# A change to a kernel

A Trainium2 kernel in Tile for eight cores. Each change is traced through the code before it is run; then its result is given, and at the end why.

## The inputs

From the reference program:

~~~python
kernel_name = 'mk_seq_postln_d1_jaxref_r4_e8eba2'
~~~

The reference program's inputs, by name, type and shape, before any split over the cores:

~~~text
L0_attn_x: bfloat16 [1, 4096, 512]
L0_attn_Wq: bfloat16 [512, 512]
L0_attn_Wk: bfloat16 [512, 512]
L0_attn_Wv: bfloat16 [512, 512]
L0_attn_Wg: bfloat16 [512, 512]
L0_attn_Wp: bfloat16 [512, 512]
L0_ffn_W_up: bfloat16 [2048, 512]
L0_ffn_W_gate: bfloat16 [2048, 512]
L0_ffn_W_down: bfloat16 [512, 2048]
~~~

## The kernel

This version passes the check below.

~~~python
from contextlib import ExitStack
import concourse.bass as bass
import concourse.tile as tile
from concourse import mybir
from concourse.bass_isa import ReduceOp as RED
from concourse.libnrt import PhysicalAddress, get_dma_mask_from_physical, logical_to_physical_core_id
AF = mybir.ActivationFunctionType
ALU = mybir.AluOpType
AX = mybir.AxisListType
ET = mybir.EngineType
F32 = mybir.dt.float32
BF16 = mybir.dt.bfloat16
I32 = mybir.dt.int32
MESH = ("core_a", "core_b", "hbm")
GROUPS = [list(range(8))]
RMS_EPS = 1.1920928955078125e-07
LN_EPS = 1e-5
Q_EPS = 1e-8
MAGIC = float(0x5F3759DF)
def input_shard_spec():
    return {
        "L0_attn_x": (None, MESH, None),
        "L0_attn_Wg": (("core_a", "core_b"), "hbm"),
        "L0_attn_Wp": (("core_a", "core_b"), "hbm"),
        "L0_ffn_W_up": (MESH, None),
        "L0_ffn_W_gate": (MESH, None),
        "L0_ffn_W_down": (None, MESH),
    }
def kernel(tc, ins, outs):
    nc = tc.nc
    x_d = ins["L0_attn_x"]
    out_d = outs[0]
    P = 128
    H = 256
    with (
        tc.sbuf_pool(name="sb", bufs=1) as sb,
        tc.sbuf_pool(name="wk", bufs=2) as wk,
        tc.psum_pool(name="ptp", bufs=2) as ptp,
        tc.psum_pool(name="pmm", bufs=6) as pmm,
        tc.manual_schedule(engines={ET.PE, ET.Activation, ET.DVE, ET.SP, ET.Pool}),
        ExitStack() as stack,
    ):
        def S(shape, dt, name, tag=None):
            return sb.tile(shape, dt, name=name, tag=tag or name)
        def mm_tile():
            return pmm.tile([P, 512], F32, name="mm")
        def tp_tile():
            return ptp.tile([P, 1024], BF16, name="tp")
        xT = S([P, 4, 512], BF16, "xT")
        wT = {n: S([P, 4, 512], BF16, f"w{n}T") for n in "kvq"}
        gp_nat = S([P, 2, 256], BF16, "gp_nat")
        g_loc = S([P, 264], BF16, "g_loc")
        p_loc = S([P, 256], BF16, "p_loc")
        ugT = S([P, 2, 4, 256], BF16, "ugT")
        dT = S([P, 2, 512], BF16, "dT")
        x_sb = S([P, 4, 512], BF16, "x_sb")
        xv = x_d[0].rearrange("(t p) d -> p t d", p=P)
        nc.sync.dma_start(out=x_sb[:, 0:2, :], in_=xv[:, 0:2, :])
        for c in (0, H):
            nc.sync.dma_start_transpose(out=wT["k"][:, :, c : c + H], in_=ins["L0_attn_Wk"][c : c + H, :])
        nc.sync.dma_start_transpose(out=xT[:, :, H:512], in_=x_d[0][H:512, :])
        nc.sync.dma_start_transpose(out=wT["v"][:, :, 0:H], in_=ins["L0_attn_Wv"][0:H, :])
        nc.sync.dma_start(out=x_sb[:, 2:4, :], in_=xv[:, 2:4, :])
        nc.sync.dma_start_transpose(out=wT["v"][:, :, H:512], in_=ins["L0_attn_Wv"][H:512, :])
        nc.sync.dma_start_transpose(out=wT["q"][:], in_=ins["L0_attn_Wq"][:, :])
        nc.sync.dma_start_transpose(out=ugT[:, 0], in_=ins["L0_ffn_W_up"][:, :])
        nc.sync.dma_start_transpose(out=ugT[:, 1], in_=ins["L0_ffn_W_gate"][:, :])
        nc.sync.dma_start_transpose(out=dT[:], in_=ins["L0_ffn_W_down"][:, :])
        warm = S([P, 512], BF16, "warm")
        nc.vector.memset(warm[:], 0.0)
        tiny = S([P, 1], F32, "tiny")
        nc.vector.memset(tiny[:], 1.0)
        tiny4 = S([P, 4], BF16, "tiny4")
        tiny2 = S([P, 1], F32, "tiny2")
        nc.vector.memset(tiny2[:], 1.0)
        eps = S([P, 1], F32, "eps")
        nc.vector.memset(eps[:], LN_EPS)
        eps4 = S([P, 1], F32, "eps4")
        nc.vector.memset(eps4[:], 4.0 * LN_EPS)
        nc.scalar.activation(out=tiny[:], in_=tiny[:], func=AF.Silu)
        ident = S([P, P], BF16, "ident")
        nc.gpsimd.memset(ident[:], 1.0)
        nc.gpsimd.affine_select(out=ident[:], in_=ident[:], compare_op=ALU.is_equal, fill=0.0, base=0, pattern=[[1, P]], channel_multiplier=-1)
        ones = S([P, P], BF16, "ones")
        nc.vector.memset(ones[:], 1.0)
        cmask = S([P, 3 * P], BF16, "cmask")
        g_all = S([P, 8, 264], BF16, "g_all")
        p_all = S([P, 8, 2, P], BF16, "p_all")
        ug_loc = [S([P, 1024], BF16, f"ug_loc{i}") for i in range(2)]
        ug_all = [S([P, 8, 1024], BF16, f"ug_all{i}") for i in range(2)]
        dn_loc = S([P, 1024], BF16, "dn_loc")
        dn_all = S([P, 8, 1024], BF16, "dn_all")
        kv_loc = S([P, 2048], BF16, "kv_loc")
        kv_rcv = S([P, 2048], BF16, "kv_rcv")
        pf_loc = S([P, 2048], BF16, "pf_loc")
        pf_rcv = S([P, 2048], BF16, "pf_rcv")
        o_loc = [S([P, 512], BF16, f"o_loc{t}") for t in range(4)]
        o_rcv = [S([P, 7, 512], BF16, f"o_rcv{t}") for t in range(4)]
        nc.gpsimd.memset(cmask[:], 1.0)
        for b in (0, 2):
            nc.gpsimd.affine_select(out=cmask[:, b * P : (b + 1) * P], in_=cmask[:, b * P : (b + 1) * P], compare_op=ALU.is_ge, fill=0.0, base=0, pattern=[[1, P]], channel_multiplier=-1)
        nc.gpsimd.memset(pf_loc[:, 0:H], 0.0)
        def ln_mv(parts, mv=None):
            if mv is None:
                mv = wk.tile([P, 2], F32, name="mv")[:]
            st = wk.tile([P, len(parts), 6], F32, name="st", tag=f"st{len(parts)}")
            for j, z in enumerate(parts):
                nc.vector.bn_stats(out=st[:, j, :], in_=z)
            nc.vector.bn_aggr(out=mv, in_=st[:].rearrange("p a b -> p (a b)"))
            return mv
        def ln_rstd(mv, e):
            y = wk.tile([P, 1], F32, name="y")
            nc.scalar.activation(out=y[:], in_=mv[:, 1:2], func=AF.Abs_reciprocal_sqrt, bias=e[:])
            return y[:]
        def ln_nmr(mv, y):
            nb = wk.tile([P, 1], F32, name="nb")
            nc.vector.scalar_tensor_tensor(out=nb[:], in0=mv[:, 0:1], scalar=-1.0, in1=y, op0=ALU.mult, op1=ALU.mult)
            return nb
        def ln_dve(out, z, mv, y):
            nc.vector.tensor_scalar(out=out, in0=z, scalar1=mv[:, 0:1], scalar2=y, op0=ALU.subtract, op1=ALU.mult)
        def ln_act(out, z, nb, y):
            nc.scalar.activation(out=out, in_=z, func=AF.Identity, scale=y, bias=nb[:])
        def rsqrt2(y, var, e, t):
            w = wk.tile([P, 2], F32, name="rs_t")
            nc.vector.tensor_scalar(out=t, in0=var, scalar1=e, scalar2=None, op0=ALU.add)
            nc.vector.tensor_scalar(out=y.bitcast(I32), in0=t.bitcast(I32), scalar1=-0.5, scalar2=MAGIC, op0=ALU.mult, op1=ALU.add)
            for _ in range(2):
                nc.vector.tensor_tensor(out=w[:], in0=y, in1=y, op=ALU.mult)
                nc.vector.scalar_tensor_tensor(out=w[:], in0=w[:], scalar=-0.5, in1=t, op0=ALU.mult, op1=ALU.mult)
                nc.vector.scalar_tensor_tensor(out=y, in0=w[:], scalar=1.5, in1=y, op0=ALU.add, op1=ALU.mult)
        def tr4(dst_tile, srcs):
            for i, s in enumerate(srcs):
                nc.tensor.transpose(dst_tile[:, i * P : (i + 1) * P], s, ident[:])
        def evac(eng, out, in_):
            if eng == "a":
                nc.scalar.copy(out=out, in_=in_)
            else:
                nc.vector.tensor_copy(out=out, in_=in_)
        wps = mm_tile()
        def warm_up(n):
            for _ in range(n):
                nc.tensor.matmul(wps[:], lhsT=warm[:, 0:P], rhs=warm[:], start=True, stop=True)
        warm_up(5)
        ss = S([P, 4], F32, "ss")
        msq = S([P, 4], F32, "msq")
        rx = S([P, 4], F32, "rx")
        k_sb = S([P, 4, 512], BF16, "k_sb")
        v_sb = S([P, 4, 512], BF16, "v_sb")
        def x_sq(t):
            junk = wk.tile([P, 512], BF16, name="junk")
            nc.scalar.activation(out=junk[:], in_=x_sb[:, t, :], func=AF.Square, scale=512.0**-0.5, accum_out=ss[:, t : t + 1])
        def x_bn(t):
            st = wk.tile([P, 6], F32, name="st_x")
            mv = wk.tile([P, 2], F32, name="mv_x")
            nc.vector.bn_stats(out=st[:], in_=x_sb[:, t, :])
            nc.vector.bn_aggr(out=mv[:], in_=st[:])
            nc.vector.scalar_tensor_tensor(out=ss[:, t : t + 1], in0=mv[:, 0:1], scalar=mv[:, 0:1], in1=mv[:, 1:2], op0=ALU.mult, op1=ALU.add)
        def x_r(h):
            c = slice(2 * h, 2 * h + 2)
            rsqrt2(rx[:, c], ss[:, c], RMS_EPS, msq[:, c])
        dg = S([P, 512], BF16, "dg")
        rb = S([P, 512], BF16, "rb")
        xnT = S([P, 4, 512], BF16, "xnT")
        def x_rb(h):
            c = slice(h * H, (h + 1) * H)
            for t in (2 * h, 2 * h + 1):
                nc.vector.tensor_scalar(out=dg[:, t * P : (t + 1) * P], in0=ident[:], scalar1=rx[:, t : t + 1], scalar2=None, op0=ALU.mult)
            nc.gpsimd.partition_all_reduce(rb[:, c], dg[:, c], P, RED.add)
        def x_mul(h):
            c = slice(h * H, (h + 1) * H)
            for kd in range(4):
                nc.vector.tensor_tensor(out=xnT[:, kd, c], in0=xT[:, kd, c], in1=rb[:, c], op=ALU.mult)
        def silu(dst, t, ps):
            nc.scalar.activation(out=dst[:, t, :], in_=ps[:], func=AF.Silu, scale=rx[:, t : t + 1])
        def x_tr(t, n):
            for k in range(0, 4, n):
                tp = mm_tile()[:].bitcast(BF16) if t else tp_tile()
                for i in range(n):
                    nc.tensor.transpose(tp[:, i * P : (i + 1) * P], x_sb[:, t, (k + i) * P : (k + i + 1) * P], ident[:])
                nc.vector.tensor_copy(out=xT[:, k : k + n, t * P : (t + 1) * P], in_=tp[:, 0 : n * P].rearrange("p (k n) -> p k n", k=n))
        x_sq(0)
        x_sq(1)
        x_tr(0, 2)
        x_tr(1, 4)
        kp = [mm_tile() for _ in range(4)]
        def proj(nm, ps, t, lo, hi):
            for kd in range(4):
                nc.tensor.matmul(ps[:, lo:hi], lhsT=xT[:, kd, t * P : (t + 1) * P], rhs=wT[nm][:, kd, lo:hi], start=kd == 0, stop=kd == 3)
        for c in (0, H):
            for t in (0, 1):
                proj("k", kp[t], t, c, c + H)
        x_r(0)
        x_rb(0)
        for t in (2, 3):
            proj("k", kp[t], t, 0, 512)
        for t in (0, 1):
            silu(k_sb, t, kp[t])
        for i, n in enumerate("gp"):
            nc.scalar.dma_start(out=gp_nat[:, i, :], in_=ins[f"L0_attn_W{n}"][:, :])
        x_sq(2)
        x_bn(3)
        x_mul(0)
        x_r(1)
        x_rb(1)
        x_mul(1)
        vp = [mm_tile() for _ in range(4)]
        for t, c in ((0, 0), (1, 0), (2, 0), (0, H), (1, H), (3, 0), (2, H), (3, H)):
            proj("v", vp[t], t, c, c + H)
        for t in (0, 1):
            silu(v_sb, t, vp[t])
        for t in (2, 3):
            silu(k_sb, t, kp[t])
        for t in (2, 3):
            silu(v_sb, t, vp[t])
        kT = S([P, 4, 4, P], BF16, "kT", tag="wkT")
        nc.sync.dma_start_transpose(out=kT[:].rearrange("p t k n -> p (t k) n"), in_=k_sb[:].rearrange("p t d -> p (t d)"))
        gtp = tp_tile()
        tr4(gtp, [gp_nat[:, i, k * P : (k + 1) * P] for i in range(2) for k in range(2)])
        kva = S([P, 2048], BF16, "kva")
        def kv_half(h):
            for kd in range(4):
                ps = mm_tile()
                for t in (2 * h, 2 * h + 1):
                    nc.tensor.matmul(ps[:], lhsT=k_sb[:, t, kd * P : (kd + 1) * P], rhs=v_sb[:, t, :], start=t == 2 * h, stop=t == 2 * h + 1)
                sl = slice(kd * 512, (kd + 1) * 512)
                if h == 0:
                    nc.scalar.copy(out=kva[:, sl], in_=ps[:])
                else:
                    nc.vector.tensor_tensor(out=kv_loc[:, sl], in0=ps[:], in1=kva[:, sl], op=ALU.add)
        asum = S([P, 3], F32, "asum")
        junk_w = S([P, 2, 1024], BF16, "junk_w", tag="pf2")
        def abs_sum(i, w, on_act):
            out = asum[:, i : i + 1]
            w = w.rearrange("p a b -> p (a b)")
            if on_act:
                nc.scalar.activation(out=junk_w[:, i - 1], in_=w, func=AF.Abs, accum_out=out)
            else:
                nc.vector.tensor_reduce(out=out, in_=w, axis=AX.X, op=ALU.add, apply_absolute_value=True)
        nc.vector.memset(g_loc[:, 262:264], 0.0)
        nc.vector.tensor_copy(out=g_loc[:, 0:256], in_=gtp[:, 0:256])
        nc.vector.tensor_copy(out=p_loc[:], in_=gtp[:, 256:512])
        cc = stack.enter_context(tc.collective(
            replica_groups=GROUPS,
            shared_outs=[g_all[:], p_all[:], ug_all[0][:], ug_all[1][:], dn_all[:], kv_rcv[:], pf_rcv[:], *[o[:] for o in o_rcv]],
            sems=11,
        ))
        sem = list(cc.sems)
        def bcast(dst, src, s, **kw):
            inc = cc.remote_dma_broadcast_einops(dst, src, remote_sem=sem[s], **kw)
            cc.wait_inc(sem[s], inc, acquire=[dst])
        kv_half(0)
        kv_half(1)
        abs_sum(0, ugT[:, 0], False)
        abs_sum(1, ugT[:, 1], True)
        abs_sum(2, dT[:], True)
        bcast(kv_rcv[:], kv_loc[:], 1, rearrange="R p (S f) -> S p (R f)", sizes={"S": 8})
        nc.vector.tensor_copy(out=g_loc[:, 256:259], in_=asum[:])
        nc.vector.tensor_tensor(out=g_loc[:, 259:262], in0=asum[:], in1=g_loc[:, 256:259], op=ALU.subtract)
        bcast(g_all[:], g_loc[:], 0, repeat="R p f -> S p R f")
        p_inc = cc.remote_dma_broadcast_einops(p_all[:].rearrange("p r k o -> p r (k o)"), p_loc[:], remote_sem=sem[2], repeat="R p f -> S p R f")
        nc.gpsimd.tensor_scalar(out=tiny2[:], in0=tiny2[:], scalar1=1.0, scalar2=None, op0=ALU.mult)
        def tern(eng, dst, src, i):
            pos = wk.tile([P, 4, P], BF16, name="pos", tag=f"pos{eng is nc.gpsimd}")
            neg = wk.tile([P, 4, P], BF16, name="neg", tag=f"neg{eng is nc.gpsimd}")
            eng.tensor_scalar(out=pos[:], in0=src, scalar1=thr[:, i : i + 1], scalar2=None, op0=ALU.is_gt)
            eng.tensor_scalar(out=neg[:], in0=src, scalar1=nthr[:, i : i + 1], scalar2=None, op0=ALU.is_lt)
            eng.tensor_tensor(out=dst, in0=pos[:], in1=neg[:], op=ALU.subtract)
        qT = S([P, 4, 512], BF16, "qT")
        tg = S([P, 4, 512], BF16, "tg")
        def proj_t(i, ot):
            ps = mm_tile()
            for kd in range(4):
                w = wT["q"][:, kd, ot * P : (ot + 1) * P] if i == 0 else g_all[:, 2 * ot + kd // 2, (kd % 2) * P : (kd % 2 + 1) * P]
                nc.tensor.matmul(ps[:], lhsT=w, rhs=xnT[:, kd, :], start=kd == 0, stop=kd == 3)
            if i == 0:
                nc.scalar.activation(out=qT[:, ot, :], in_=ps[:], func=AF.Silu)
            else:
                nc.scalar.activation(out=tg[:, ot, :], in_=ps[:], func=AF.Tanh, scale=0.5)
        for ot in range(4):
            proj_t(0, ot)
        sps = [mm_tile(), mm_tile()]
        for kds in ((0, 1, 2), (3,)):
            for h in range(2):
                b = h * H
                for kd in kds:
                    nc.tensor.matmul(sps[h][:, 0:H], lhsT=kT[:, 2 * h, kd, :], rhs=qT[:, kd, b : b + H], start=kd == 0, stop=False)
                    nc.tensor.matmul(sps[h][:, H : H + P], lhsT=kT[:, 2 * h + 1, kd, :], rhs=qT[:, kd, b + P : b + H], start=False, stop=kd == 3)
        sh1 = S([P, 8, H], BF16, "sh1", tag="og0")
        sh2 = S([P, 8, H], BF16, "sh2", tag="wvT")
        kr = kv_rcv[:].rearrange("p (r f) -> p r f", r=8)
        pl = pf_loc[:].rearrange("p (r f) -> p r f", r=8)
        nc.vector.tensor_copy(out=sh1[:, 0], in_=kr[:, 0])
        nc.vector.tensor_tensor(out=sh1[:, 1:7], in0=kr[:, 1:7], in1=kr[:, 0:6], op=ALU.add)
        nc.vector.tensor_copy(out=pl[:, 1:3], in_=sh1[:, 0:2])
        nc.vector.tensor_tensor(out=sh2[:, 2:7], in0=sh1[:, 2:7], in1=sh1[:, 0:5], op=ALU.add)
        nc.vector.tensor_copy(out=pl[:, 3:5], in_=sh2[:, 2:4])
        nc.vector.tensor_tensor(out=pl[:, 5:6], in0=sh2[:, 4:5], in1=kr[:, 0:1], op=ALU.add)
        nc.vector.tensor_tensor(out=pl[:, 6:7], in0=sh2[:, 5:6], in1=sh1[:, 1:2], op=ALU.add)
        nc.vector.tensor_tensor(out=pl[:, 7:8], in0=sh2[:, 6:7], in1=sh2[:, 2:3], op=ALU.add)
        pf_inc = cc.remote_dma_broadcast_einops(pf_rcv[:], pf_loc[:], remote_sem=sem[2], rearrange="R p (S f) -> S p (R f)", sizes={"S": 8})
        cc.wait_inc(sem[2], p_inc + pf_inc, acquire=[pf_rcv[:], p_all[:]])
        sT = []
        for h in range(2):
            s = S([P, 3 * P], BF16, f"sT{h}")
            nc.vector.tensor_tensor(out=s[:], in0=sps[h][:, 0 : 3 * P], in1=cmask[:], op=ALU.mult)
            sT.append(s)
        for ot in range(3):
            proj_t(1, ot)
        sbp = mm_tile()
        nc.tensor.matmul(sbp[:, 0:48], lhsT=ones[:], rhs=g_all[:, :, 256:262], start=True, stop=True)
        ssw = S([P, 3], F32, "ssw")
        nc.vector.tensor_reduce(out=ssw[:], in_=sbp[:, 0:48].rearrange("p (r h c) -> p c r h", r=8, c=3), axis=AX.XY, op=ALU.add)
        scl = S([P, 3], F32, "scl")
        thr = S([P, 3], F32, "thr")
        nthr = S([P, 3], F32, "nthr")
        sgd = S([P, 1], F32, "sgd")
        nc.vector.tensor_scalar(out=scl[:], in0=ssw[:], scalar1=1.0 / 1048576.0, scalar2=Q_EPS, op0=ALU.mult, op1=ALU.add)
        nc.vector.tensor_scalar(out=thr[:], in0=scl[:], scalar1=0.5, scalar2=None, op0=ALU.mult)
        nc.vector.tensor_scalar(out=nthr[:], in0=scl[:], scalar1=-0.5, scalar2=None, op0=ALU.mult)
        nc.vector.tensor_tensor(out=sgd[:], in0=scl[:, 1:2], in1=scl[:, 2:3], op=ALU.mult)
        def ug_tern(eng, et):
            for i in range(2):
                tern(eng, ug_loc[et][:, i * 512 : (i + 1) * 512].rearrange("p (k e) -> p k e", k=4), ugT[:, i, :, et * P : (et + 1) * P], i)
            bcast(ug_all[et][:], ug_loc[et][:], 3 + et, repeat="R p f -> S p R f")
        ug_tern(nc.vector, 0)
        ug_tern(nc.gpsimd, 1)
        proj_t(1, 3)
        nc.scalar.activation(out=tiny[:], in_=tiny[:], func=AF.Abs_reciprocal_sqrt)
        og = S([P, 4, 512], BF16, "og", tag="kv_loc")
        pf2 = S([P, 2048], BF16, "pf2")
        po = {}
        def pv(h, *prs, e2s=(0, 1)):
            for pr in prs:
                if e2s[0] == 0:
                    po[h, pr] = mm_tile()
                ps = po[h, pr]
                for e2 in e2s:
                    et = 2 * pr + e2
                    c = e2 * H
                    nc.tensor.matmul(ps[:, c : c + H], lhsT=v_sb[:, 2 * h, et * P : (et + 1) * P], rhs=sT[h][:, 0:H], start=e2 == 0, stop=False)
                    nc.tensor.matmul(ps[:, c + P : c + H], lhsT=v_sb[:, 2 * h + 1, et * P : (et + 1) * P], rhs=sT[h][:, H : H + P], start=False, stop=False)
        def inter(h, pr):
            st = (pf_rcv, pf2)[h]
            ps = po[h, pr]
            for e2 in range(2):
                et = 2 * pr + e2
                c = e2 * H
                for kd in range(4):
                    nc.tensor.matmul(ps[:, c : c + H], lhsT=st[:, kd * 512 + et * P : kd * 512 + (et + 1) * P], rhs=qT[:, kd, h * H : (h + 1) * H], start=False, stop=e2 == 1 and kd == 3)
        def gate(h, pr):
            nc.vector.scalar_tensor_tensor(
                out=og[:, 2 * pr : 2 * pr + 2, h * H : (h + 1) * H],
                in0=tg[:, 2 * pr : 2 * pr + 2, h * H : (h + 1) * H],
                scalar=1.0,
                in1=po[h, pr][:].rearrange("p (e n) -> p e n", e=2),
                op0=ALU.add,
                op1=ALU.mult,
            )
        x1 = S([P, 4, 512], BF16, "x1")
        x1T = S([P, 4, 512], BF16, "x1T")
        zp = [None] * 4
        def out_proj(t, *ets):
            if 0 in ets:
                zp[t] = mm_tile()
            for et in ets:
                nc.tensor.matmul(zp[t][:], lhsT=og[:, et, t * P : (t + 1) * P], rhs=p_all[:, et // 2 :: 2, et % 2, :], start=et == 0, stop=et == 3)
        def resid(t, z=None):
            if z is None:
                z = wk.tile([P, 512], F32, name="z")[:]
            nc.vector.scalar_tensor_tensor(out=z, in0=x_sb[:, t, :], scalar=2.0, in1=zp[t][:], op0=ALU.mult, op1=ALU.add)
            return z
        def x1_tr(t, eng):
            tp = tp_tile()
            tr4(tp, [x1[:, t, kd * P : (kd + 1) * P] for kd in range(4)])
            evac(eng, x1T[:, :, t * P : (t + 1) * P], tp[:, 0:512].rearrange("p (k n) -> p k n", k=4))
        pv(0, 0, 1)
        for pr in range(2):
            inter(0, pr)
            gate(0, pr)
            c = slice(0, 512) if pr == 0 else slice(512, 2048)
            nc.vector.tensor_tensor(out=pf2[:, c], in0=pf_rcv[:, c], in1=kva[:, c], op=ALU.add)
        pv(1, 0)
        pv(1, 1, e2s=(0,))
        out_proj(0, 0, 1, 2, 3)
        out_proj(1, 0, 1, 2, 3)
        z0 = resid(0)
        mv0 = ln_mv([z0])
        y0 = ln_rstd(mv0, eps4)
        z1 = resid(1)
        nb0 = ln_nmr(mv0, y0)
        ln_act(x1[:, 0, :], z0, nb0, y0)
        pv(1, 1, e2s=(1,))
        inter(1, 0)
        gate(1, 0)
        mv1 = ln_mv([z1])
        y1 = ln_rstd(mv1, eps4)
        inter(1, 1)
        gate(1, 1)
        nb1 = ln_nmr(mv1, y1)
        ln_act(x1[:, 1, :], z1, nb1, y1)
        x1_tr(0, "d")
        out_proj(2, 0, 1)
        out_proj(3, 0, 1)
        out_proj(2, 2, 3)
        out_proj(3, 2, 3)
        x1_tr(1, "a")
        z23 = S([P, 2, 512], F32, "z23", tag="k_sb")
        mv23 = wk.tile([P, 2, 2], F32, name="mv23")
        y23 = wk.tile([P, 2], F32, name="y23")
        for i in range(2):
            resid(2 + i, z23[:, i])
        for i in range(2):
            ln_mv([z23[:, i]], mv23[:, i])
        nc.scalar.activation(out=y23[:], in_=mv23[:, :, 1], func=AF.Abs_reciprocal_sqrt, bias=eps4[:])
        nc.scalar.activation(out=tiny[:], in_=tiny[:], func=AF.Silu)
        for i in range(2):
            ln_dve(x1[:, 2 + i, :], z23[:, i], mv23[:, i], y23[:, i : i + 1])
        def tiny_read(a):
            n = a.shape[-1]
            nc.gpsimd.tensor_scalar(out=tiny4[:, 0:n], in0=a, scalar1=0.0, scalar2=None, op0=ALU.mult)
        def dn_tern(et):
            tern(nc.gpsimd, dn_loc[:, et * 512 : (et + 1) * 512].rearrange("p (k e) -> p k e", k=4), dT[:, et].rearrange("p (k e) -> p k e", k=4), 2)
        hT = [S([P, 4, 512], BF16, f"hT{i}", tag=n) for i, n in enumerate(("wkT", "wvT", "xT", "xnT"))]
        def ug_tiles(n):
            pu = mm_tile()
            if n <= H:
                return pu[:, 0:n], pu[:, n : 2 * n]
            return pu[:, 0:n], mm_tile()[:, 0:n]
        def ug_mm(pp, j, lo, hi, off=0):
            R, et = j % 8, j // 8
            for i, ps in enumerate(pp):
                for kd in range(4):
                    w = (i * 4 + kd) * P
                    nc.tensor.matmul(ps[:, off : off + hi - lo], lhsT=ug_all[et][:, R, w : w + P], rhs=x1T[:, kd, lo:hi], start=kd == 0, stop=kd == 3)
        def ug_act(pp, j, lo, hi):
            n = hi - lo
            gu, pg = pp
            su = wk.tile([P, 512], BF16, name="su")
            nc.scalar.activation(out=su[:, 0:n], in_=gu, func=AF.Silu, scale=scl[:, 0:1])
            nc.vector.scalar_tensor_tensor(out=hT[j // 4][:, j % 4, lo:hi], in0=pg, scalar=sgd[:], in1=su[:, 0:n], op0=ALU.mult, op1=ALU.mult)
        def up_gate(j, lo, hi):
            pp = ug_tiles(hi - lo)
            ug_mm(pp, j, lo, hi)
            ug_act(pp, j, lo, hi)
        NA = 8
        def acc(out, a, b, op=ALU.add):
            nc.vector.tensor_tensor(out=out, in0=a, in1=b, op=op)
        PAIRS = ((4, 5), (9, 10), (12, 13))
        wsum = [S([P, 4, 2, 2, P], BF16, f"ws{i}", tag=n) for i, n in enumerate(("v_sb", "x_sb", "wqT"))]
        xsum = S([P, 4, 2, H], BF16, "xsum", tag="qT")
        def w_blk(pi, r, k):
            j = PAIRS[pi][r]
            return ug_all[j // 8][:, j % 8, :].rearrange("p (i k e) -> p i k e", i=2, k=4)[:, :, 2 * k : 2 * k + 2, :]
        def x_blk(k, h):
            return x1T[:, 2 * k : 2 * k + 2, h * H : (h + 1) * H]
        def w_sums(eng, pi):
            s = [wsum[pi][:, n] for n in range(4)]
            eng.tensor_tensor(out=s[0], in0=w_blk(pi, 1, 0), in1=w_blk(pi, 1, 1), op=ALU.add)
            eng.tensor_tensor(out=s[1], in0=s[0], in1=w_blk(pi, 0, 0), op=ALU.subtract)
            eng.tensor_tensor(out=s[2], in0=w_blk(pi, 0, 0), in1=w_blk(pi, 1, 0), op=ALU.subtract)
            eng.tensor_tensor(out=s[3], in0=w_blk(pi, 0, 1), in1=s[1], op=ALU.subtract)
        def x_sums():
            t = [xsum[:, n] for n in range(4)]
            acc(t[0], x_blk(0, 1), x_blk(0, 0), ALU.subtract)
            acc(t[1], x_blk(1, 1), t[0], ALU.subtract)
            acc(t[2], x_blk(1, 1), x_blk(0, 1), ALU.subtract)
            acc(t[3], t[1], x_blk(1, 0), ALU.subtract)
        def pair(pi, j, lo=0, hi=512):
            def prod(m):
                ps = mm_tile()
                a = {1: w_blk(pi, 0, 0), 2: w_blk(pi, 0, 1), 3: wsum[pi][:, 3], 4: w_blk(pi, 1, 1), 5: wsum[pi][:, 0], 6: wsum[pi][:, 1], 7: wsum[pi][:, 2]}[m]
                b = {1: x_blk(0, 0), 2: x_blk(1, 0), 3: x_blk(1, 1), 4: xsum[:, 3], 5: xsum[:, 0], 6: xsum[:, 1], 7: xsum[:, 2]}[m]
                for i in range(2):
                    for k in range(2):
                        nc.tensor.matmul(ps[:, i * H : (i + 1) * H], lhsT=a[:, i, k, :], rhs=b[:, k, :], start=k == 0, stop=k == 1)
                return ps[:]
            def out_a(c):
                su = wk.tile([P, 512], BF16, name="su")
                nc.scalar.activation(out=su[:, 0:H], in_=c[:, 0:H], func=AF.Silu, scale=scl[:, 0:1])
                return su
            def out_v(r, h, c, su):
                j = PAIRS[pi][r]
                nc.vector.scalar_tensor_tensor(out=hT[j // 4][:, j % 4, h * H : (h + 1) * H], in0=c[:, H:512], scalar=sgd[:], in1=su[:, 0:H], op0=ALU.mult, op1=ALU.mult)
            uu = S([P, 2, 512], F32, f"uu{pi}", tag=("kva", "kv_loc", "pf_loc")[pi])
            cx = S([P, 2, 512], F32, f"cx{pi}", tag=("pf2", "og0", "k_sb")[pi])
            u2, u3, c11, c22 = uu[:, 0], uu[:, 1], cx[:, 0], cx[:, 1]
            s1 = wk.tile([P, 512], F32, name="z")[:]
            p1 = prod(1)
            nc.scalar.copy(out=s1, in_=p1)
            p2 = prod(2)
            acc(c11, s1, p2)
            s00 = out_a(c11)
            p6 = prod(6)
            acc(u2, s1, p6)
            p5 = prod(5)
            out_v(0, 0, c11, s00)
            c12 = s1
            acc(c12, u2, p5)
            pp = ug_tiles(hi - lo)
            ug_mm(pp, j, lo, hi)
            p7 = prod(7)
            p4 = prod(4)
            p3 = prod(3)
            ug_act(pp, j, lo, hi)
            acc(u3, u2, p7)
            acc(c22, u3, p5)
            s11 = out_a(c22)
            acc(u3, u3, p4, ALU.subtract)
            s10 = out_a(u3)
            out_v(1, 1, c22, s11)
            acc(c12, c12, p3)
            s01 = out_a(c12)
            out_v(1, 0, u3, s10)
            out_v(0, 1, c12, s01)
        def a_blk(i, k, g):
            return hT[2 * (1 - k) + g][:, :, i * P : (i + 1) * P]
        sap = {}
        def a_sums_for(t, tags):
            sap[t] = [S([P, 2, 8, P], BF16, f"sa{t}_{i}", tag=n) for i, n in enumerate(tags)]
        def b_blk(k, n):
            c = (1 - k) * 512 + n * H
            return dn_all[:, :, c : c + H]
        def a_sum(eng, t, n, gs=(0, 1)):
            s = [sap[t][m // 2][:, m % 2] for m in range(4)]
            for g in gs:
                c = slice(4 * g, 4 * g + 4)
                p, q, op = ((a_blk(t + 1, 0, g), a_blk(t + 1, 1, g), ALU.add), (s[0][:, c], a_blk(t, 0, g), ALU.subtract), (a_blk(t, 0, g), a_blk(t + 1, 0, g), ALU.subtract), (a_blk(t, 1, g), s[1][:, c], ALU.subtract))[n]
                eng.tensor_tensor(out=s[n][:, c], in0=p, in1=q, op=op)
        sbm = [g_all[:, :, 0:H], p_all[:].rearrange("p r k o -> p r (k o)"), kv_rcv[:].rearrange("p (r f) -> p r f", r=8), pf_rcv[:].rearrange("p (r f) -> p r f", r=8)]
        def b_sums():
            tl = [S([P, 2, H], BF16, f"tl{i}", tag=n) for i, n in enumerate(("gp_nat", "dg"))]
            s = [tl[n // 2][:, n % 2] for n in range(4)]
            def blk(k, n):
                c = (1 - k) * 512 + n * H
                return dn_loc[:, c : c + H]
            for n, (p, q) in enumerate(((blk(0, 1), blk(0, 0)), (blk(1, 1), s[0]), (blk(1, 1), blk(0, 1)), (blk(1, 0), s[1]))):
                nc.gpsimd.tensor_tensor(out=s[n], in0=p, in1=q, op=ALU.subtract)
            tiny_read(dn_all[:, :, 0:1].rearrange("p r o -> p (r o)")[:, 0:4])
            inc = 0
            for n in (1, 0, 2, 3):
                inc += cc.remote_dma_broadcast_einops(sbm[n], s[n], remote_sem=sem[10], repeat="R p f -> S p R f")
            cc.wait_inc(sem[10], inc, acquire=sbm)
        def st_a(t, m, k):
            if m in (1, 2, 4):
                return a_blk(t + m // 4, int(m > 1), k // 4)[:, k % 4, :]
            n = {5: 0, 6: 1, 7: 2, 3: 3}[m]
            return sap[t][n // 2][:, n % 2, k]
        def st_b(m, k):
            if m in (1, 2, 3):
                return b_blk(int(m > 1), m // 3)[:, k, :]
            return sbm[{5: 0, 6: 1, 7: 2, 4: 3}[m]][:, k]
        pp = [ug_tiles(H), ug_tiles(H)]
        for c in (0, P):
            for j in (0, 1):
                ug_mm(pp[j], j, c, c + P, c)
        for j in (0, 1):
            ug_act(pp[j], j, 0, H)
        w_sums(nc.gpsimd, 0)
        dn_tern(0)
        w_sums(nc.gpsimd, 1)
        dn_tern(1)
        tiny_read(x1[:, :, 0:1].rearrange("p t o -> p (t o)"))
        bcast(dn_all[:], dn_loc[:], 5, repeat="R p f -> S p R f")
        w_sums(nc.gpsimd, 2)
        for j in (2, 3):
            up_gate(j, 0, H)
        x1_tr(2, "d")
        x1_tr(3, "a")
        x_sums()
        up_gate(6, 0, H)
        up_gate(7, 0, H)
        pair(0, 8)
        up_gate(0, H, 512)
        up_gate(1, H, 512)
        pair(1, 11)
        up_gate(2, H, 512)
        pair(2, 3, H)
        up_gate(14, 0, 512)
        up_gate(15, 0, 512)
        b_sums()
        a_sums_for(0, ("x_sb", "wqT"))
        for n in (0, 1, 3, 2):
            a_sum(nc.gpsimd, 0, n, (0,))
        a_sum(nc.vector, 0, 0, (1,))
        up_gate(6, H, 512)
        a_sum(nc.vector, 0, 1, (1,))
        up_gate(7, H, 512)
        a_sum(nc.vector, 0, 3, (1,))
        a_sum(nc.vector, 0, 2, (1,))
        a_sums_for(2, ("kv_loc", "pf_loc"))
        def prod(t, m):
            ps = mm_tile()
            for k in range(8):
                nc.tensor.matmul(ps[:, 0:H], lhsT=st_a(t, m, k), rhs=st_b(m, k), start=k == 0, stop=k == 7)
            return ps[:, 0:H]
        ov = out_d[0].rearrange("(r t p) d -> t p r d", r=8, p=P)
        def send(t):
            s = sem[6 + t]
            if t == 3:
                nc.scalar.dma_start(out=ov[t][:, 0, :], in_=o_loc[t][:])
            for arm in tc.SwitchCoreId([ET.Pool, ET.SP], n=512):
                rank = arm.logical % 8
                phys = [logical_to_physical_core_id(arm.logical - rank + r, node_id_4=arm.node_id_4, trn_type="TRN2") for r in range(8)]
                masks = [get_dma_mask_from_physical(phys[r], phys[0]) for r in range(8)]
                if rank == 0:
                    if t < 3:
                        nc.sync.dma_start(out=ov[t][:, 0, :], in_=o_loc[t][:])
                    cc.wait_inc(s, sum(m.bit_count() for m in masks[1:]), acquire=[o_rcv[t][:]])
                    nc.sync.dma_start(out=ov[t][:, 1:8, :], in_=o_rcv[t][:])
                else:
                    to = PhysicalAddress.from_phys(phys[0], node_id=arm.node_id_4)
                    cc.remote_dma(o_rcv[t][:, rank - 1, :], o_loc[t][:], remote_sem=s, pid=to.pnc, routing_id=to.rid, dma_engine_mask=masks[rank])
        V, G = nc.vector, nc.gpsimd
        zz = [S([P, 2, 512], F32, "z01", tag="qT"), S([P, 2, 512], F32, "z23b", tag="k_sb")]
        def quads(t):
            z = zz[t // 2]
            uw = S([P, 5, H], F32, f"uw{t}", tag="og0")
            return (z[:, 0, 0:H], z[:, 0, H:512], z[:, 1, 0:H], z[:, 1, H:512]) + tuple(uw[:, i] for i in range(5))
        def plus_x1(o, p, t, c):
            G.tensor_tensor(out=o, in0=p, in1=x1[:, t, c * H : (c + 1) * H], op=ALU.add)
        def stat(st, n, z):
            nc.vector.bn_stats(out=st[:, n, :], in_=z)
        def aggr(st):
            mv = wk.tile([P, 2], F32, name="mv")
            nc.vector.bn_aggr(out=mv[:], in_=st[:].rearrange("p a b -> p (a b)"))
            return mv[:]
        za1, za2, zb1, zb2, s1, u2, v12, v21, v22 = quads(0)
        st0 = wk.tile([P, 1, 6], F32, name="st0")
        st1 = wk.tile([P, 2, 6], F32, name="st1b")
        p1 = prod(0, 1)
        nc.scalar.copy(out=s1, in_=p1)
        nc.scalar.activation(out=tiny[:], in_=tiny[:], func=AF.Abs_reciprocal_sqrt)
        plus_x1(za1, s1, 0, 0)
        a_sum(G, 2, 2, (0,))
        a_sum(V, 2, 0)
        p2 = prod(0, 2)
        acc(za1, za1, p2)
        a_sum(V, 2, 1, (0,))
        p6 = prod(0, 6)
        acc(u2, s1, p6)
        plus_x1(v12, u2, 0, 1)
        plus_x1(v22, u2, 1, 1)
        plus_x1(v21, u2, 1, 0)
        a_sum(G, 2, 2, (1,))
        a_sum(V, 2, 1, (1,))
        a_sum(V, 2, 3, (0,))
        p5 = prod(0, 5)
        acc(za2, v12, p5)
        a_sum(V, 2, 3, (1,))
        p3 = prod(0, 3)
        acc(za2, za2, p3)
        stat(st0, 0, zz[0][:, 0])
        acc(zb2, v22, p5)
        mv = aggr(st0)
        y = ln_rstd(mv, eps)
        p7 = prod(0, 7)
        acc(zb2, zb2, p7)
        ln_dve(o_loc[0][:], zz[0][:, 0], mv, y)
        send(0)
        acc(zb1, v21, p7)
        stat(st1, 1, zb2)
        p4 = prod(0, 4)
        acc(zb1, zb1, p4)
        stat(st1, 0, zb1)
        mv1 = aggr(st1)
        zo1 = zz[0][:, 1]
        za1, za2, zb1, zb2, s1, u2, v12, v21, v22 = quads(2)
        st2 = wk.tile([P, 3, 6], F32, name="st2b")
        st3 = wk.tile([P, 2, 6], F32, name="st3b")
        p1 = prod(2, 1)
        nc.scalar.copy(out=s1, in_=p1)
        plus_x1(za1, s1, 2, 0)
        y1 = ln_rstd(mv1, eps)
        p2 = prod(2, 2)
        acc(za1, za1, p2)
        nb1 = ln_nmr(mv1, y1)
        ln_act(o_loc[1][:], zo1, nb1, y1)
        send(1)
        stat(st2, 0, za1)
        p6 = prod(2, 6)
        acc(u2, s1, p6)
        acc(v12, u2, x1[:, 2, H:512])
        plus_x1(v22, u2, 3, 1)
        plus_x1(v21, u2, 3, 0)
        p5 = prod(2, 5)
        acc(za2, v12, p5)
        qh = wk.tile([P, H], BF16, name="qh")
        acc(qh[:], v22, p5)
        G.tensor_tensor(out=zb1, in0=v21, in1=qh[:], op=ALU.subtract)
        Q = H // 2
        p3 = [mm_tile()[:, 0:Q] for _ in range(2)]
        for n in range(2):
            c = slice(n * Q, (n + 1) * Q)
            for k in range(8):
                nc.tensor.matmul(p3[n], lhsT=st_a(2, 3, k), rhs=st_b(3, k)[:, c], start=k == 0, stop=k == 7)
            acc(za2[:, c], za2[:, c], p3[n])
        for n in range(2):
            stat(st2, 1 + n, za2[:, n * Q : (n + 1) * Q])
        mv = aggr(st2)
        y = ln_rstd(mv, eps)
        zb2 = mm_tile()[:, 0:H]
        for k in range(8):
            nc.tensor.matmul(zb2, lhsT=st_a(2, 7, k), rhs=st_b(7, k), start=k == 0, stop=False)
        nc.tensor.matmul(zb2, lhsT=ident[:], rhs=qh[:], start=False, stop=True)
        ln_dve(o_loc[2][:], zz[1][:, 0], mv, y)
        send(2)
        zh = wk.tile([P, H], BF16, name="zh")
        acc(zh[:], zb1, zb2)
        p4 = mm_tile()[:, 0:H]
        for k in range(8):
            nc.tensor.matmul(p4, lhsT=st_a(2, 4, k), rhs=st_b(4, k), start=k == 0, stop=False)
        nc.tensor.matmul(p4, lhsT=ident[:], rhs=zh[:], start=False, stop=True)
        stat(st3, 0, zb2)
        stat(st3, 1, p4)
        mv = aggr(st3)
        zd = wk.tile([P, H], F32, name="zd")
        nc.vector.tensor_scalar(out=zd[:], in0=zb2, scalar1=mv[:, 0:1], scalar2=None, op0=ALU.subtract)
        y = ln_rstd(mv, eps)
        nc.scalar.activation(out=o_loc[3][:, H:512], in_=zd[:], func=AF.Copy, scale=y)
        ln_dve(o_loc[3][:, 0:H], p4, mv, y)
        send(3)
~~~

## The check

Each version is built for the chip and then run in the instruction-level simulator with its race detector on. The run must end, and the outputs must be finite and agree with the reference within bounds. A version can fail by a data race, a semaphore race, a deadlock, NaN or inf, wrong values, a read of memory that it has not written, or a refusal by the build. The simulator fills memory that was never written with NaN and refuses most reads of bytes that still belong to an earlier tile. Tile gives a tile its slot at its first write; tiles of one tag take their slots in the order in which the code first writes them, while other ready work may be reordered; a deadlock over slots is found when the kernel is built. The race detector takes semaphore waits and drains, with what follows from them, as order. Queue order serves between TensorE's matmuls and transposes, except in the row-tile case below; on another engine it does not order a compute instruction's write after an earlier compute instruction's read, whatever the distance. It also counts as data races, when nothing orders them, two engines on one PSUM bank and 32-partition quadrant, reads included; two matmuls from different row tiles of one tiling mode into one bank and quadrant; and two Pool instructions in which different Q7 cores both read or both write the same 16 partitions, the cores being counted from each operand's start partition. A wait on an engine's compute instruction covers its earlier compute instructions. Most reads of SBUF or PSUM bytes last written under another tensor's name are refused, padding included.

## Change 1, to the kernel above

~~~diff
--- before.py
+++ after.py
@@ -437,7 +437,13 @@
             gu, pg = pp
             su = wk.tile([P, 512], BF16, name="su")
             nc.scalar.activation(out=su[:, 0:n], in_=gu, func=AF.Silu, scale=scl[:, 0:1])
-            nc.vector.scalar_tensor_tensor(out=hT[j // 4][:, j % 4, lo:hi], in0=pg, scalar=sgd[:], in1=su[:, 0:n], op0=ALU.mult, op1=ALU.mult)
+            h = hT[j // 4][:, j % 4, lo:hi]
+            if hi == 512:
+                sg = wk.tile([P, 512], BF16, name="sg")
+                nc.scalar.activation(out=sg[:, 0:n], in_=pg, func=AF.Copy, scale=sgd[:])
+                nc.vector.tensor_tensor(out=h, in0=sg[:, 0:n], in1=su[:, 0:n], op=ALU.mult)
+            else:
+                nc.vector.scalar_tensor_tensor(out=h, in0=pg, scalar=sgd[:], in1=su[:, 0:n], op0=ALU.mult, op1=ALU.mult)
         def up_gate(j, lo, hi):
             pp = ug_tiles(hi - lo)
             ug_mm(pp, j, lo, hi)
@@ -578,6 +584,7 @@
         up_gate(14, 0, 512)
         up_gate(15, 0, 512)
         b_sums()
+        a_sums_for(2, ("kv_loc", "pf_loc"))
         a_sums_for(0, ("x_sb", "wqT"))
         for n in (0, 1, 3, 2):
             a_sum(nc.gpsimd, 0, n, (0,))
@@ -586,8 +593,9 @@
         a_sum(nc.vector, 0, 1, (1,))
         up_gate(7, H, 512)
         a_sum(nc.vector, 0, 3, (1,))
+        for n in (0, 1, 3, 2):
+            a_sum(nc.gpsimd, 2, n, (0,))
         a_sum(nc.vector, 0, 2, (1,))
-        a_sums_for(2, ("kv_loc", "pf_loc"))
         def prod(t, m):
             ps = mm_tile()
             for k in range(8):
@@ -631,11 +639,9 @@
         nc.scalar.copy(out=s1, in_=p1)
         nc.scalar.activation(out=tiny[:], in_=tiny[:], func=AF.Abs_reciprocal_sqrt)
         plus_x1(za1, s1, 0, 0)
-        a_sum(G, 2, 2, (0,))
-        a_sum(V, 2, 0)
+        a_sum(V, 2, 0, (1,))
         p2 = prod(0, 2)
         acc(za1, za1, p2)
-        a_sum(V, 2, 1, (0,))
         p6 = prod(0, 6)
         acc(u2, s1, p6)
         plus_x1(v12, u2, 0, 1)
@@ -643,7 +649,6 @@
         plus_x1(v21, u2, 1, 0)
         a_sum(G, 2, 2, (1,))
         a_sum(V, 2, 1, (1,))
-        a_sum(V, 2, 3, (0,))
         p5 = prod(0, 5)
         acc(za2, v12, p5)
         a_sum(V, 2, 3, (1,))
@@ -684,9 +689,9 @@
         plus_x1(v21, u2, 3, 0)
         p5 = prod(2, 5)
         acc(za2, v12, p5)
-        qh = wk.tile([P, H], BF16, name="qh")
-        acc(qh[:], v22, p5)
-        G.tensor_tensor(out=zb1, in0=v21, in1=qh[:], op=ALU.subtract)
+        qh = wk.tile([P, 512], BF16, name="sg")[:, 0:H]
+        acc(qh, v22, p5)
+        G.tensor_tensor(out=zb1, in0=v21, in1=qh, op=ALU.subtract)
         Q = H // 2
         p3 = [mm_tile()[:, 0:Q] for _ in range(2)]
         for n in range(2):
@@ -701,15 +706,15 @@
         zb2 = mm_tile()[:, 0:H]
         for k in range(8):
             nc.tensor.matmul(zb2, lhsT=st_a(2, 7, k), rhs=st_b(7, k), start=k == 0, stop=False)
-        nc.tensor.matmul(zb2, lhsT=ident[:], rhs=qh[:], start=False, stop=True)
+        nc.tensor.matmul(zb2, lhsT=ident[:], rhs=qh, start=False, stop=True)
         ln_dve(o_loc[2][:], zz[1][:, 0], mv, y)
         send(2)
-        zh = wk.tile([P, H], BF16, name="zh")
-        acc(zh[:], zb1, zb2)
+        zh = wk.tile([P, 512], BF16, name="sg")[:, 0:H]
+        acc(zh, zb1, zb2)
         p4 = mm_tile()[:, 0:H]
         for k in range(8):
             nc.tensor.matmul(p4, lhsT=st_a(2, 4, k), rhs=st_b(4, k), start=k == 0, stop=False)
-        nc.tensor.matmul(p4, lhsT=ident[:], rhs=zh[:], start=False, stop=True)
+        nc.tensor.matmul(p4, lhsT=ident[:], rhs=zh, start=False, stop=True)
         stat(st3, 0, zb2)
         stat(st3, 1, p4)
         mv = aggr(st3)
~~~

### Trace

1. Hunks in order.
 - `ug_act`: where `hi == 512`, ScalarE reads `pg` from PSUM into a new `wk` tile `sg` ([128, 512] bf16, two slots) and VectorE multiplies `sg` by `su`. Other calls keep the fused form.
 - `a_sums_for(2, ("kv_loc", "pf_loc"))` moves up, ahead of `a_sums_for(0, …)`.
 - A Pool loop `for n in (0, 1, 3, 2): a_sum(nc.gpsimd, 2, n, (0,))` is added after `a_sum(nc.vector, 0, 3, (1,))`.
 - In quad 0, `a_sum(G, 2, 2, (0,))`, `a_sum(V, 2, 1, (0,))` and `a_sum(V, 2, 3, (0,))` go, and `a_sum(V, 2, 0)` becomes group 1 only.
 - `qh` and `zh` become the first 256 columns of tiles named `sg`, and their uses lose `[:]`.

2. `ug_act`, operands. `nc.scalar.activation(out=sg[:, 0:n], in_=pg, func=AF.Copy, scale=sgd[:])` takes fp32 from PSUM, a [128,1] fp32 SBUF scale, and writes bf16 to SBUF. The Trainium skill's ScalarE page allows per-partition scale pointers and lists copy as present in every table set, so the active Silu set serves. `sgd` is written by VectorE from `scl` long before the first `ug_act`. Every operand starts at partition 0, so the two SBUF inputs of the multiply share a quadrant.

3. `ug_act`, which calls take the branch? `up_gate(j, 0, H)` and the first two calls `ug_act(pp[j], j, 0, H)` have `hi` = 256 and do not. `pair(0, 8)`, `pair(1, 11)`, `pair(2, 3, H)`, `up_gate(0, H, 512)`, `(1, …)`, `(2, …)`, `(14, 0, 512)`, `(15, …)`, `(6, H, 512)` and `(7, H, 512)` do.
 With n = 256, `pg` is `pu[:, 256:512]`, the same bank as `gu`. Could two engines now meet on that bank? Both reads are ScalarE's now, and VectorE touches only SBUF in this branch. With n = 512 the two lie in separate banks, each written by PE and read by ScalarE. These are tracked tile accesses, so the wait between PE and ScalarE is generated.
 The local `h` shadows nothing used later in `ug_act`.

4. Slots of `su` and `sg`. First `sg` comes in `pair(0, 8)`, second in `up_gate(0, H, 512)`, third in `up_gate(1, H, 512)`; the third needs the multiply of the first. That multiply sits on VectorE before anything that depends on the third. A middle trip, `pair(1, 11)`: the ScalarE order is copy s1, s00's Silu, then su, sg, then s11, s10, s01. VectorE has `acc(c11)`, `acc(u2)`, `out_v(0,0)`, `acc(c12)`, the multiply, `acc(u3)`, `acc(c22)`, and so on.
 The su of `ug_act` frees at the multiply, before s10 wants its slot. s01 wants s11's slot, and `out_v(1, 1, c22, s11)` precedes it in the code. No instruction waits on one behind it.

5. PSUM banks in `pair(0, 8)`: p1, p2, p6, p5, gate, up fill six; p7 needs p1's bank, p4 needs p2's, p3 needs p6's. p1 has readers `nc.scalar.copy`, p2 `acc(c11)`, p6 `acc(u2)`, all issued ahead of `ug_act`. The next `mm` tile after p3 takes a bank of `pp`; p5's is freed later, by `acc(c22, u3, p5)`, which stands behind the multiply of `ug_act` on VectorE. The two banks of `pp` are now freed by ScalarE, whose queue ahead holds only Silu of c11. No ring closes.

6. Precision. `sg` rounds `pg*sgd` to bf16 once more before a product that lands in bf16 anyway. It is a plain elementwise scale, not an accumulation. The added relative error is about 2^-9 per element on half or more of the hidden values, averaged by the down projection over many terms; the same size as the rounding of `su`. The bounds are not printed, so this is small rather than proven.

7. Moved `a_sums_for(2, …)`. It only creates tiles `sa2_0` (tag `kv_loc`) and `sa2_1` (tag `pf_loc`); slots come at first write. The tag `kv_loc` holds `kv_loc`, `og`, `uu1`, then `sa2_0`; tag `pf_loc` holds `pf_loc`, `uu2`, then `sa2_1`. `uu1` is used last in `pair(1, 11)`, `uu2` in `pair(2, 3, H)`, both before. `a_sums_for(0, …)` uses `x_sb` and `wqT`, which are other tags. Each is 2·8·128·2 = 4096 bytes, as the tag already holds.

8. The Pool loop. Are its inputs written? `a_blk(3, 0, 0)` is `hT[2][:, :, 384:512]`, j = 8 to 11; `a_blk(3, 1, 0)` is `hT[0]`, j = 0 to 3. `a_blk(2, …)` takes columns 256:384 of the same. j = 8 full from `pair(0, 8)`, 9 and 10 from PAIRS entry 1, 11 from `pair(1, 11)`; j = 0, 1, 2 upper halves from `up_gate(…, H, 512)`, j = 3 from `pair(2, 3, H)`. All are written before the loop in code order.
 By n: 0 writes s[0][0:4]; 1 reads it and writes s[1]; 3 reads s[1] and writes s[3]; 2 writes s[2]. Order 0, 1, 3, 2 respects this.

9. Pool neighbours. Consecutive Pool instructions are no barrier between Q7 cores, but here every operand starts at partition 0 over 128, so core k reads only what core k wrote. The RAW edges are also tracked through tiles. Ahead of the loop stands `b_sums` with its `wait_inc(sem[10], …)`; every peer's broadcasts come before its own wait, and the new work is after it, so no peer waits on the loop. Behind it come `plus_x1` and the sends.

10. Removed sums, coverage for t = 2. n = 0: Pool group 0, VectorE group 1. n = 1: Pool 0, `a_sum(V, 2, 1, (1,))`. n = 2: Pool 0, `a_sum(G, 2, 2, (1,))`. n = 3: Pool 0, `a_sum(V, 2, 3, (1,))`. `st_a` for t = 2 reads all eight k of each; nothing is missing or doubled. The removed lines carried no explicit waits. Pool columns 0:4 and VectorE columns 4:8 of one tile are disjoint bytes.

11. Group 1 inputs: j = 4, 5, 6, 7 and 12 to 15 upper halves; `up_gate(6, H, 512)`, `(7, H, 512)`, pairs 0 and 2, and `up_gate(14/15, 0, 512)` all precede quad 0.

12. `qh`, `zh`. Shape and name match `sg`; `mm_tile` shows that unassigned tiles go by `name`, so they share its two slots. Space: before, 2·512 + 2·512 = 2048 bytes; now 2·1024 = 2048 bytes, no growth. `qh` needs the multiply of `up_gate(6, H, 512)`, `zh` that of `up_gate(7, H, 512)`; both are long issued. Reads are `qh` by Pool and PE, `zh` by PE, over exactly the 256 columns written, so no stale half of an older `sg` is read. Every `qh[:]` and `zh[:]` in the file is replaced. PE operands remain bf16 with `ident`.

13. Weighing. No fault was found. The riskiest new access is the early Pool write into the slots of `uu1` and `uu2`; it closes on the last readers `out_v(1, 0, u3, s10)` of `pair(1, …)` and `pair(2, …)`, tracked before the slot is given. The remaining doubt is the extra bf16 rounding of `sg`, and any unseen builder limit. The forecast is that this version will pass.

Verdict before the run: it passes the check (chance of passing: 88 in 100).

### Result

The version passed the check.

## Why change 1 passed

A near version was refused by the build:

~~~text
ValueError: Not enough space for pool "wk" with 23.0625 kb per partition, max_allocated=0 in MemoryType.SB. There was 22.5 kb per partition left
Pool allocated at kernel.py:44
~~~

From that version to this one:

~~~diff
--- before.py
+++ after.py
@@ -690,7 +690,7 @@
         p5 = prod(2, 5)
         acc(za2, v12, p5)
-        qh = wk.tile([P, H], BF16, name="qh")
-        acc(qh[:], v22, p5)
-        G.tensor_tensor(out=zb1, in0=v21, in1=qh[:], op=ALU.subtract)
+        qh = wk.tile([P, 512], BF16, name="sg")[:, 0:H]
+        acc(qh, v22, p5)
+        G.tensor_tensor(out=zb1, in0=v21, in1=qh, op=ALU.subtract)
         Q = H // 2
         p3 = [mm_tile()[:, 0:Q] for _ in range(2)]
@@ -707,13 +707,13 @@
         for k in range(8):
             nc.tensor.matmul(zb2, lhsT=st_a(2, 7, k), rhs=st_b(7, k), start=k == 0, stop=False)
-        nc.tensor.matmul(zb2, lhsT=ident[:], rhs=qh[:], start=False, stop=True)
+        nc.tensor.matmul(zb2, lhsT=ident[:], rhs=qh, start=False, stop=True)
         ln_dve(o_loc[2][:], zz[1][:, 0], mv, y)
         send(2)
-        zh = wk.tile([P, H], BF16, name="zh")
-        acc(zh[:], zb1, zb2)
+        zh = wk.tile([P, 512], BF16, name="sg")[:, 0:H]
+        acc(zh, zb1, zb2)
         p4 = mm_tile()[:, 0:H]
         for k in range(8):
             nc.tensor.matmul(p4, lhsT=st_a(2, 4, k), rhs=st_b(4, k), start=k == 0, stop=False)
-        nc.tensor.matmul(p4, lhsT=ident[:], rhs=zh[:], start=False, stop=True)
+        nc.tensor.matmul(p4, lhsT=ident[:], rhs=zh, start=False, stop=True)
         stat(st3, 0, zb2)
         stat(st3, 1, p4)
~~~

The tightest place is space in pool `wk`. Its `sg` adds two slots of 1024 bytes, 2048 in all. The near version kept `qh` and `zh` under their own names, each two slots of 512 bytes, another 2048. The message gives 23.0625 kb wanted and 22.5 left, over by 0.5625 kb (576 bytes).

The printed `wk` tiles, small ones padded to 32 bytes, sum to 11808 bytes per copy with `sg`, `qh` and `zh`. Twice that is 23616 bytes, exactly 23.0625 KiB. Here `wk.tile([P, 512], BF16, name="sg")[:, 0:H]` serves both, so the pool needs 21.0625 KiB and fits, the same as before the change. The rule comes from the code and the message: a tile given no tag goes by its name, and a pool takes `bufs` times its largest tile per tag.

Sharing is safe. `qh` and `zh` are the eleventh and twelfth `sg` tiles and follow those of `up_gate(6, H, 512)` and `up_gate(7, H, 512)`, whose multiplies come earlier on VectorE. Only the 256 columns just written are read. Moving only one of `qh` and `zh` would leave 22.0625 KiB, which should also fit (not run).

On a chip. No chip run of this version is shown, and a pass in the simulator leaves that open.

The trace in hindsight. The forecast was right. Step 12 decided it: "2·512 + 2·512 = 2048" against "2·1024 = 2048 bytes, no growth", which the near version's message confirms.

Step 5 is false: ScalarE's queue "holds only Silu of c11"; in `pair`, `nc.scalar.copy(out=s1, in_=p1)` also stands ahead, which forms no ring.

Step 6 is false: "half or more of the hidden values". Through `sg` go j = 8, 11, 14, 15 on 512 tokens and j = 0, 1, 2, 3, 6, 7 on 256, so 3584 of 8192, or 43.75 %. Step 9's "no peer waits on the loop" is false as worded: the `sem[10]` broadcasts do not depend on the loop, but rank 0 waits for its peers' `send(2)` and `send(3)`, whose data need the loop's sums. The pass shows that this closes no ring, and the `wait_inc` in `b_sums` only declares a count and holds no engine. The pass settles step 6's doubt about the bounds, which were not printed, and step 13's about an unseen builder limit.

To carry over. When a change adds a new tile name to a nearly full rotating pool, add up `bufs` times each tag's padded size; if later tiles take over that name to pay for it, check that the earlier holders' last readers come first and that only freshly written columns are read.
